# A change to a kernel

A Trainium2 kernel in Tile for eight cores. Each change is traced through the code before it is run; then its result is given, and at the end why.

## The reference

~~~python
import numpy as np
import jax
import jax.numpy as jnp
def _softmax(x, axis=-1):
    return jax.nn.softmax(x, axis=axis)
def _gelu(x):
    return jax.nn.gelu(x, approximate=True)
def _silu(x):
    return jax.nn.silu(x)
def _sigmoid(x):
    return jax.nn.sigmoid(x)
def _layernorm(x, axis=-1, eps=1e-05):
    m = jnp.mean(x, axis=axis, keepdims=True)
    v = jnp.var(x, axis=axis, keepdims=True)
    return (x - m) / jnp.sqrt(v + eps)
def _scatter_add(tgt, idx, src, axis=0):
    return tgt.at[idx].add(src)
def _segment_sum(src, seg, n):
    return jax.ops.segment_sum(src, seg, n)
kernel_name = 'mk_prb_d1_jaxref_r4_a5c8c1'
def setup_float32(seed: int=0):
    np.random.seed(seed)
    _w = jnp.asarray
    def _L0_attn_setup():
        import jax, jax.numpy as jnp
        import numpy as np
        import math
        NUM_HEADS = 8
        EMB = 256
        HEAD_DIM = 128
        B, T = (1, 1024)
        def sinusoidal_pe(T, d, dtype=jnp.float32):
            pos = jnp.arange(T, dtype=dtype)[:, None]
            inv_freq = jnp.exp(-math.log(10000.0) * jnp.arange(0, d, 2, dtype=dtype) / d)
            ang = pos * inv_freq[None, :]
            pe = jnp.zeros((T, d), dtype=dtype)
            pe = pe.at[:, 0::2].set(jnp.sin(ang))
            pe = pe.at[:, 1::2].set(jnp.cos(ang))
            return pe
        key = jax.random.key(0)
        ks = jax.random.split(key, 6)
        s = lambda fan_in: 1.0 / math.sqrt(fan_in)
        x = jax.random.normal(ks[0], (B, T, EMB), dtype=jnp.float32)
        Wq = jax.random.normal(ks[1], (EMB, NUM_HEADS * HEAD_DIM), dtype=jnp.float32) * s(EMB)
        bq = jax.random.normal(ks[2], (NUM_HEADS * HEAD_DIM,), dtype=jnp.float32) * s(EMB)
        Wkv = jax.random.normal(ks[3], (EMB, 2 * HEAD_DIM), dtype=jnp.float32) * s(EMB)
        bkv = jax.random.normal(ks[4], (2 * HEAD_DIM,), dtype=jnp.float32) * s(EMB)
        Wo = jax.random.normal(ks[5], (NUM_HEADS * HEAD_DIM, EMB), dtype=jnp.float32) * s(NUM_HEADS * HEAD_DIM)
        return {'x': x, 'Wq': Wq, 'bq': bq, 'Wkv': Wkv, 'bkv': bkv, 'Wo': Wo}
    _L0_attn_in = _L0_attn_setup()
    def _L0_ffn_setup():
        import jax, jax.numpy as jnp
        import numpy as np
        DIM = 256
        def _reference_tuple_inner(x, W_r, W_k, W_v, mu_r, mu_k):
            B, T, C = x.shape
            x_prev = jnp.concatenate([jnp.zeros((B, 1, C), x.dtype), x[:, :-1, :]], axis=1)
            xr = mu_r * x + (1.0 - mu_r) * x_prev
            xk = mu_k * x + (1.0 - mu_k) * x_prev
            r = jax.nn.sigmoid(jnp.einsum('btc,dc->btd', xr, W_r))
            k = jnp.einsum('btc,dc->btd', xk, W_k)
            k_act = jnp.square(jax.nn.relu(k))
            out = r * jnp.einsum('btc,dc->btd', k_act, W_v)
            new_state = x[:, -1, :]
            return (out, new_state)
        key = jax.random.key(0)
        ks = jax.random.split(key, 6)
        B, T, C = (8, 512, DIM)
        x = jax.random.normal(ks[0], (B, T, C), dtype=jnp.float32)
        s = 1.0 / np.sqrt(C)
        W_r = jax.random.uniform(ks[1], (C, C), jnp.float32, -s, s)
        W_k = jax.random.uniform(ks[2], (C, C), jnp.float32, -s, s)
        W_v = jax.random.uniform(ks[3], (C, C), jnp.float32, -s, s)
        mu_r = jax.random.uniform(ks[4], (C,), jnp.float32)
        mu_k = jax.random.uniform(ks[5], (C,), jnp.float32)
        return {'x': x, 'W_r': W_r, 'W_k': W_k, 'W_v': W_v, 'mu_r': mu_r, 'mu_k': mu_k}
    _L0_ffn_in = _L0_ffn_setup()
    _d = {'L0_attn_x': _L0_attn_in['x'], 'L0_attn_Wq': _L0_attn_in['Wq'], 'L0_attn_bq': _L0_attn_in['bq'], 'L0_attn_Wkv': _L0_attn_in['Wkv'], 'L0_attn_bkv': _L0_attn_in['bkv'], 'L0_attn_Wo': _L0_attn_in['Wo'], 'L0_ffn_W_r': _L0_ffn_in['W_r'], 'L0_ffn_W_k': _L0_ffn_in['W_k'], 'L0_ffn_W_v': _L0_ffn_in['W_v'], 'L0_ffn_mu_r': _L0_ffn_in['mu_r'], 'L0_ffn_mu_k': _L0_ffn_in['mu_k']}
    _x0 = _d['L0_attn_x']
    _d['L0_attn_x'] = jax.random.normal(jax.random.fold_in(jax.random.key(0), 1), (8, 1024, 256), dtype=_x0.dtype)
    del _x0
    return _d
def reference_float32(L0_attn_x, L0_attn_Wq, L0_attn_bq, L0_attn_Wkv, L0_attn_bkv, L0_attn_Wo, L0_ffn_W_r, L0_ffn_W_k, L0_ffn_W_v, L0_ffn_mu_r, L0_ffn_mu_k):
    def _L0_attn_ref(x, Wq, bq, Wkv, bkv, Wo):
        import jax, jax.numpy as jnp
        import numpy as np
        import math
        NUM_HEADS = 8
        EMB = 256
        HEAD_DIM = 128
        B, T = (1, 1024)
        def sinusoidal_pe(T, d, dtype=jnp.float32):
            pos = jnp.arange(T, dtype=dtype)[:, None]
            inv_freq = jnp.exp(-math.log(10000.0) * jnp.arange(0, d, 2, dtype=dtype) / d)
            ang = pos * inv_freq[None, :]
            pe = jnp.zeros((T, d), dtype=dtype)
            pe = pe.at[:, 0::2].set(jnp.sin(ang))
            pe = pe.at[:, 1::2].set(jnp.cos(ang))
            return pe
        Bsz, Tlen, E = x.shape
        q = (x @ Wq + bq).reshape(Bsz, Tlen, NUM_HEADS, HEAD_DIM)
        kv = x @ Wkv + bkv
        k, v = (kv[..., :HEAD_DIM], kv[..., HEAD_DIM:])
        q = jnp.transpose(q, (0, 2, 1, 3))
        pe = sinusoidal_pe(Tlen, HEAD_DIM, x.dtype)
        q = q + pe[None, None, :, :]
        k = k + pe[None, :, :]
        scale = 1.0 / math.sqrt(HEAD_DIM)
        scores = jnp.einsum('bhqd,bkd->bhqk', q, k) * scale
        causal = jnp.tril(jnp.ones((Tlen, Tlen), dtype=bool))
        scores = jnp.where(causal[None, None, :, :], scores, jnp.finfo(scores.dtype).min)
        probs = jax.nn.softmax(scores, axis=-1)
        attn = jnp.einsum('bhqk,bkd->bhqd', probs, v)
        out = jnp.transpose(attn, (0, 2, 1, 3)).reshape(Bsz, Tlen, NUM_HEADS * HEAD_DIM)
        return out @ Wo
    def _L0_ffn_ref(x, W_r, W_k, W_v, mu_r, mu_k):
        import jax, jax.numpy as jnp
        import numpy as np
        DIM = 256
        def _reference_tuple_inner(x, W_r, W_k, W_v, mu_r, mu_k):
            B, T, C = x.shape
            x_prev = jnp.concatenate([jnp.zeros((B, 1, C), x.dtype), x[:, :-1, :]], axis=1)
            xr = mu_r * x + (1.0 - mu_r) * x_prev
            xk = mu_k * x + (1.0 - mu_k) * x_prev
            r = jax.nn.sigmoid(jnp.einsum('btc,dc->btd', xr, W_r))
            k = jnp.einsum('btc,dc->btd', xk, W_k)
            k_act = jnp.square(jax.nn.relu(k))
            out = r * jnp.einsum('btc,dc->btd', k_act, W_v)
            new_state = x[:, -1, :]
            return (out, new_state)
        return _reference_tuple_inner(x, W_r, W_k, W_v, mu_r, mu_k)[0]
    x = L0_attn_x
    xn = _layernorm(x, axis=-1)
    x = x + _L0_attn_ref(xn, L0_attn_Wq, L0_attn_bq, L0_attn_Wkv, L0_attn_bkv, L0_attn_Wo) + _L0_ffn_ref(xn, L0_ffn_W_r, L0_ffn_W_k, L0_ffn_W_v, L0_ffn_mu_r, L0_ffn_mu_k)
    return x
_drawn_inputs = setup_float32
def setup_float32(seed=0):
    import zlib
    import numpy as np
    out = dict(_drawn_inputs(seed))
    spreads = {}
    factors = {'L0_attn_bq': 4.922, 'L0_ffn_W_r': 3.247, 'L0_ffn_mu_r': 6.534}
    for name, (base, spread) in spreads.items():
        noise = np.random.default_rng([zlib.crc32(name.encode()), seed]).standard_normal(out[name].shape)
        drawn = base * np.exp(spread * noise) if base else spread * noise
        out[name] = jnp.asarray(drawn.astype(out[name].dtype))
    for name, factor in factors.items():
        out[name] = (out[name] * factor).astype(out[name].dtype)
    return out
def setup_inputs():
    return {k: jnp.asarray(v).astype(jnp.bfloat16) for k, v in setup_float32(0).items()}
def reference(**inputs):
    out = reference_float32(**{k: v.astype(jnp.float32) for k, v in inputs.items()})
    return jax.tree.map(lambda v: v.astype(jnp.bfloat16), out)
~~~

## The kernel

This version passes the check below. Parts that the changes do not touch are left out, as marked.

~~~python
import math
import numpy as np
import concourse.bass as bass
import concourse.tile as tile
from concourse import mybir
from concourse.kernels.custom_comms.operand import get_peer_info
from concourse.kernels.custom_comms.mesh import tile_mesh_allgather_device
from concourse.libnrt import ArmIdentity
BF16 = mybir.dt.bfloat16
I32 = mybir.dt.int32
F32 = mybir.dt.float32
ACTF = mybir.ActivationFunctionType
ALU = mybir.AluOpType
PE, ACT, DVE, POOL, SP = (
    mybir.EngineType.PE,
    mybir.EngineType.Activation,
    mybir.EngineType.DVE,
    mybir.EngineType.Pool,
    mybir.EngineType.SP,
)
T, E, H, D = 1024, 256, 8, 128
NT = T // 128
SCALE = 1.0 / math.sqrt(D)
EPS = 1e-5
HGROUPS = [(0, 3), (3, 3), (6, 2)]
LAST_GROUPS = [(0, 3), (3, 3), (6, 1), (7, 1)]
REC_LO, REC_HI = 1e-25, 1e25
ORDER = [2, 1, 3, 0, 4, 5, 6, 7]
DMA_GROUPS = {qt: 3 for qt in ORDER[:-2]} | {ORDER[-2]: 2}
SWAP_BUSY, SWAP_NS = 4900, 2500
SCHEDULE = """
q04a S st6 q05d rs6 S q07d q06d st4 S S n6 rs4 mu P P S n4 w2 S P S P x6d S P S x4a P P S S q15d q11p md1 P S
S q12p q14d S P S P q10d P k1 S mix011 S P P mix010 S q13p S q17p mix000 S P q16d S P F2 S P S P v1 S F1 S S P
P mix111 P S P S P mix110 P S S fk01 P P S P S P P mix001 mix101 P S S P fk10 P S fk11 S P S P P S S F3 S P S
fk00 fr00 P mix100 S fr01 P S S P P S fr11 P P S P fv00 S P P S fv01 S S P fr10 S P S P fv10 F0 P F4 S S T62
F5 P P S S P P S fv11 F6 S S A2 P P P P S T70 P P R2 T71 P A3 U2 P F7 R3 U3
"""
SENDS = [(2, 2), (0, 2), (4, 2), (6, 1), (7, 1)]
def input_shard_spec():
    return {"L0_attn_x": (("core_a", "core_b", "hbm"), None, None)}
def _pe_table():
    pos = np.arange(T, dtype=np.float32)[:, None]
    inv = np.exp(-math.log(10000.0) * np.arange(0, D, 2, dtype=np.float32) / D).astype(np.float32)
    ang = pos * inv[None, :]
    pe = np.zeros((T, D), np.float32)
    pe[:, 0::2] = np.sin(ang)
    pe[:, 1::2] = np.cos(ang)
    return np.ascontiguousarray(pe.T)
class _Model:
    HOP = {"pe": 250, "act": 170, "dve": 160, "pool": 170}
    def __init__(self):
        self.t = {"pe": 6480, "act": 7200, "dve": 6350, "pool": 3000}
        self.sp = 0
        self.sends = []
        self.sent = 0
        self.got, self.cur = {}, {}
        self.final = 0
        self.ready = {}
        self.rings = {"m": [5600, 5600], "o": [5600, 5600], "s": [5600, 7500], "on": [0] * 6, "ot": [0]}
    def after_prologue(self):
        self.t = {"pe": 9070, "act": 8870, "dve": 10080, "pool": 11680}
        self.ready.update({("x", 0): 6100, ("x", 2): 6500, ("k", 0): 8120, ("v", 0): 10240, ("md", 0): 11810})
        self.ready.update({("q", 0, 0): 8780, ("q", 0, 1): 9740, ("q", 0, 2): 9040, ("q", 0, 3): 9550})
        self.rings = {"m": [9040, 9550], "o": [8780, 8460], "s": [10240, 8120]}
    def op(self, eng, ns, *needs):
        start = max([self.t[eng]] + [self.at(n) for n in needs])
        self.t[eng] = start + ns
        return start + ns + self.HOP[eng]
    def at(self, need):
        return need if isinstance(need, (int, float)) else self.ready.get(need, 1e12)
    def slot(self, ring):
        return min(self.rings[ring])
    def pick(self, ring, i=None):
        r = self.rings[ring]
        i = r.index(min(r)) if i is None else i
        self.got[ring], self.cur[ring] = r[i], i
        r[i] = 1e12
        return i
    def free(self, ring, when, i=None):
        self.rings[ring][self.cur[ring] if i is None else i] = when
def _core_table():
    arms = [ArmIdentity(k, n=512) for k in range(512)]
    return {(a.pa.node_id, a.logical % 128): a.pa for a in arms}
def kernel(tc: tile.TileContext, ins: dict, outs: list) -> None:
    import ml_dtypes
    nc = tc.nc
    out = outs[0]
    x = ins["L0_attn_x"][0]
    cores = _core_table()
    pe_np = _pe_table().astype(ml_dtypes.bfloat16)
    pe_dram = nc.inline_tensor(pe_np, name="pe_table")
    from contextlib import ExitStack
    with ExitStack() as es:
        cst = es.enter_context(tc.sbuf_pool(name="cst", bufs=1))
        wrk = es.enter_context(tc.sbuf_pool(name="wrk", bufs=2))
        pts = es.enter_context(tc.sbuf_pool(name="pts", bufs=12))
        ps_s = es.enter_context(tc.psum_pool(name="ps_s", bufs=2))
        ps_o = es.enter_context(tc.psum_pool(name="ps_o", bufs=2))
        ps_m = es.enter_context(tc.psum_pool(name="ps_m", bufs=2))
        x_sb = cst.tile([128, NT, E], BF16, name="x_sb")
        xr_ = x.rearrange("(t p) e -> p t e", p=128)
        wkv = cst.tile([128, 2, 256], BF16, name="wkv")
        wq = cst.tile([128, 2, H * D], BF16, name="wq")
        pe = cst.tile([128, T], BF16, name="pe")
        rows = cst.tile([16, 128], BF16, name="rows")
        rows_mu = cst.tile([16, 128], BF16, name="rows_mu")
        bv = cst.tile([128, D], BF16, name="bv")
        wffn = cst.tile([128, 3, 2, 256], BF16, name="wffn")
        wo = cst.tile([128, H, E], BF16, name="wo")
        eps_t = cst.tile([128, 1], F32, name="eps_t")
        nc.vector.memset(eps_t[:], EPS)
        scr = cst.tile([128, 2], F32, name="scr")
        nc.sync.dma_start(out=x_sb[:, 0:2, :], in_=xr_[:, 0:2, :])
        nc.sync.dma_start(out=x_sb[:, 2:4, :], in_=xr_[:, 2:4, :])
        nc.sync.dma_start(out=wkv[:], in_=ins["L0_attn_Wkv"].rearrange("(c p) n -> p c n", p=128))
        nc.sync.dma_start(out=wq[:], in_=ins["L0_attn_Wq"].rearrange("(c p) n -> p c n", p=128))
        nc.sync.dma_start(out=pe[:], in_=pe_dram[:, :])
        nc.sync.dma_start(out=x_sb[:, 4:8, :], in_=xr_[:, 4:8, :])
        nc.scalar.activation(scr[:, 0:1], eps_t[:], ACTF.Sqrt)
        wsrc = [ins[n].rearrange("(c p) n -> p c n", p=128) for n in ("L0_ffn_W_r", "L0_ffn_W_k", "L0_ffn_W_v")]
        nc.scalar.dma_start(out=wffn[:, 0], in_=wsrc[0])
        nc.scalar.dma_start(out=wffn[:, 1], in_=wsrc[1])
        nc.scalar.dma_start(out=rows[0:8, :], in_=ins["L0_attn_bq"].rearrange("(h d) -> h d", d=D))
        nc.scalar.dma_start(out=rows[8:10, :], in_=ins["L0_attn_bkv"].rearrange("(c d) -> c d", d=D))
        nc.sync.dma_start(out=wffn[:, 2], in_=wsrc[2])
        nc.sync.dma_start(out=wo[:], in_=ins["L0_attn_Wo"].rearrange("(h d) e -> d h e", d=D))
        sp_rank = nc.sync.partition_id()
        ones = cst.tile([128, 128], BF16, name="ones")
        nc.vector.memset(ones[:], 1.0)
        warm = cst.tile([128, 512], BF16, name="warm")
        nc.vector.memset(warm[:], 0.0)
        ident = cst.tile([128, 128], BF16, name="ident")
        nc.gpsimd.affine_select(
            out=ident[:], in_=ones[:], pattern=[[-1, 128]], compare_op=ALU.is_equal,
            fill=0.0, base=0, channel_multiplier=1,
        )
        mhalf = cst.tile([128, 4], F32, name="mhalf")
        nc.gpsimd.memset(mhalf[:], -0.5)
        nc.gpsimd.dma_start(out=bv[:], in_=ins["L0_attn_bkv"][D : 2 * D].partition_broadcast(128))
        nc.gpsimd.dma_start(out=rows_mu[0:2, :], in_=ins["L0_ffn_mu_r"].rearrange("(c d) -> c d", d=128))
        nc.gpsimd.dma_start(out=rows_mu[2:4, :], in_=ins["L0_ffn_mu_k"].rearrange("(c d) -> c d", d=128))
        xT = cst.tile([128, 2, T + 2], BF16, name="xT")
        nc.vector.memset(xT[:, :, 0:1], 0.0)
        vaug = cst.tile([128, NT, D + 1], BF16, name="vaug")
        nc.vector.memset(vaug[:, :, D : D + 1], 1.0)
        recv = []
        for i, (q0, n) in enumerate(SENDS):
            halves = [(0, 4), (4, 8)] if i == len(SENDS) - 1 else [(0, 8)]
            for lo, hi in halves:
                r = cst.tile([128, hi - lo, n * E], BF16, name=f"recv{i}_{lo}")
                recv.append((i, lo, hi, r))
        recs = cst.tile([128, NT * H], F32, name="recs")
        flag = cst.tile([128, 1], I32, name="flag")
        flags = cst.tile([128, 8, 1], I32, name="flags")
        mine = [cst.tile([128, n * E], BF16, name=f"mine{i}") for i, (q0, n) in enumerate(SENDS)]
        mv = cst.tile([128, NT, 2], F32, name="mv")
        rstd = cst.tile([128, NT], F32, name="rstd")
        kT = cst.tile([128, T], BF16, name="kT")
        qT = cst.tile([128, H, T], BF16, name="qT")
        y = cst.tile([128, NT, E], F32, name="y")
        wT = cst.tile([128, 3, 2, 256], BF16, name="wT")
        cols = cst.tile([128, 16], F32, name="cols")
        def psum(ring, shape, dtype, slot=None):
            return pools[ring].tile(shape, dtype, name=f"{ring}{M.pick(ring, slot)}", bufs=1)
        pools = {"s": ps_s, "o": ps_o, "m": ps_m}
        def warm_up(n):
            pw = psum("m", [128, 512], F32, 0)
            for _ in range(n):
                nc.tensor.matmul(pw[:], warm[:, 0:128], warm[:], start=True, stop=True)
        def ln_recip(t0):
            nc.vector.reciprocal(rstd[:, t0 : t0 + 2], rstd[:, t0 : t0 + 2])
        def ln_stats(t0, n, between=lambda: None):
            for t in range(t0, t0 + n):
                st = wrk.tile([128, 6], F32, name="st", bufs=8)
                nc.vector.bn_stats(out=st[:], in_=x_sb[:, t, :])
                sts[t] = st
            for t in range(t0, t0 + n):
                nc.vector.bn_aggr(out=mv[:, t, :], in_=sts[t][:])
                if t == t0:
                    between()
        def ln_rstd(t0, n):
            if t0 < 4:
                nc.scalar.activation(rstd[:, t0 : t0 + n], mv[:, t0 : t0 + n, 1], ACTF.Sqrt, bias=eps_t[:])
            else:
                ve = wrk.tile([128, 4], F32, name="ve")
                nc.gpsimd.tensor_scalar(ve[:, 0:n], mv[:, t0 : t0 + n, 1], EPS, None, ALU.add)
                nc.gpsimd.tensor_tensor(rstd[:, t0 : t0 + n], ve[:, 0:n], mhalf[:, 0:n], ALU.pow)
        sts = {}
        def ln_norm(t0):
            res = []
            for t in (t0, t0 + 1):
                xn = wrk.tile([128, E], BF16, name="xn", bufs=8)
                nc.vector.tensor_scalar(
                    xn[:], x_sb[:, t, :], mv[:, t, 0:1], rstd[:, t : t + 1], ALU.subtract, ALU.mult
                )
                res.append(xn)
            return res
        def ln_model(t0, what):
            if what == "st":
                M.ready["st", t0] = M.op("dve", 890)
            elif what == "rs":
                M.ready["rs", t0] = M.op("pool", 950, ("st", t0))
            else:
                M.ready["n", t0] = M.op("dve", 520, ("rs", t0))
        def ln_transpose(t0, xns, how):
            pt = psum("m", [128, 2, 256], BF16, {0: 1, 2: 0}.get(t0))
            for i, xn in enumerate(xns):
                for c in range(2):
                    nc.tensor.transpose(
                        pt[:, c, i * 128 : (i + 1) * 128], xn[:, c * 128 : (c + 1) * 128], ident[:]
                    )
            if t0 >= 4:
                e = M.op("pe", 266, ("n", t0), M.got["m"])
                M.ready["x", t0] = M.op("dve", 330, e) if how == "d" else M.op("act", 480, e)
                M.free("m", M.ready["x", t0])
            return pt
        def ln_copy(t0, pt, how):
            if how == "d":
                nc.vector.tensor_copy(xT[:, :, 1 + t0 * 128 : 1 + (t0 + 2) * 128], pt[:])
            else:
                nc.scalar.copy(out=xT[:, :, 1 + t0 * 128 : 1 + (t0 + 2) * 128], in_=pt[:])
        def bias_cols(src, c0, n):
            pt = psum("m", [128, 16], BF16, None if c0 else 1)
            nc.tensor.transpose(pt[:, 0:n], src[0:n, :], ident[0:n, 0:n])
            nc.scalar.copy(out=cols[:, c0 : c0 + n], in_=pt[:, 0:n])
            if c0:
                e = M.op("pe", 111, M.got["m"])
                M.ready["mu"] = M.op("act", 60, e)
                M.free("m", M.ready["mu"])
        M = _Model()
        started = []
        def k_half(hf):
# ... lines 233 to 235 left out
            for a in (0, 256) if hf == 0 else (0,):
# ... lines 237 to 242 left out
                if a == 0 and hf == 0:
                    early_q(0)
            nc.vector.scalar_tensor_tensor(kT[:, cs], pk[:], cols[:, 8:9], pe[:, cs], ALU.add, ALU.add)
            e = M.op("pe", 527, ("x", 4 * hf), ("x", 4 * hf + 2), M.got[ring])
            M.ready["k", hf] = M.op("dve", 660, e)
            M.free(ring, M.ready["k", hf])
        def v_half(hf):
# ... lines 250 to 258 left out
            nc.vector.tensor_tensor(
                vaug[:, hf * 4 : hf * 4 + 4, 0:D], pv[:], bv[:].unsqueeze(1).to_broadcast([128, 4, D]), ALU.add
            )
            e = M.op("pe", 529, ("x", 4 * hf), ("x", 4 * hf + 2), M.got[ring])
            M.ready["v", hf] = M.op("dve", 600, e)
            M.free(ring, M.ready["v", hf])
        eq = {}
        def early_q(h):
            eq[h] = psum("o", [128, 512], F32, h)
            for c in range(2):
                nc.tensor.matmul(
                    eq[h][:, 0:256], wq[:, c, h * D : (h + 1) * D], xT[:, c, 1:257], start=c == 0, stop=c == 1
                )
        def finish_q(h):
            pq = eq[h]
            for c in range(2):
                nc.tensor.matmul(
                    pq[:, 256:512], wq[:, c, h * D : (h + 1) * D], xT[:, c, 257:513], start=c == 0, stop=c == 1
                )
            e = M.op("pe", 270)
            if h == 0:
                nc.vector.scalar_tensor_tensor(
                    qT[:, h, 0:512], pq[:], cols[:, h : h + 1], pe[:, 0:512], ALU.add, ALU.add
                )
                M.ready["q", 0, h] = r = M.op("dve", 660, e)
            else:
                nc.scalar.activation(qT[:, h, 0:512], pq[:], ACTF.Identity, bias=cols[:, h : h + 1])
                r = M.op("act", 570, e)
                nc.gpsimd.tensor_tensor(qT[:, h, 0:512], qT[:, h, 0:512], pe[:, 0:512], ALU.add)
                M.ready["q", 0, h] = M.op("pool", 1100, r)
            done.add(("q", 0, h))
        def q_half(hf, h, how):
            cs = slice(hf * 512, (hf + 1) * 512)
            early = hf == 0 and h in (2, 3)
            ring = "o" if not early and not started and M.slot("o") < M.slot("m") else "m"
            pq = psum(ring, [128, 512], F32, h - 2 if early else None)
            e = M.op("pe", 790 if how == "a" else 527, M.got[ring], ("x", 4 * hf), ("x", 4 * hf + 2))
            for c in range(2):
                nc.tensor.matmul(
                    pq[:], wq[:, c, h * D : (h + 1) * D], xT[:, c, 1 + hf * 512 : 1 + (hf + 1) * 512],
                    start=c == 0, stop=c == 1 and how != "a",
                )
            if how == "d":
                nc.vector.scalar_tensor_tensor(qT[:, h, cs], pq[:], cols[:, h : h + 1], pe[:, cs], ALU.add, ALU.add)
                M.ready["q", hf, h] = r = M.op("dve", 660, e)
            else:
                if how == "a":
                    nc.tensor.matmul(pq[:], ident[:], pe[:, cs], start=False, stop=True)
                nc.scalar.activation(qT[:, h, cs], pq[:], ACTF.Identity, bias=cols[:, h : h + 1])
                M.ready["q", hf, h] = r = M.op("act", 570, e)
                if how == "p":
                    nc.gpsimd.tensor_tensor(qT[:, h, cs], qT[:, h, cs], pe[:, cs], ALU.add)
                    M.ready["q", hf, h] = M.op("pool", 1100, r)
            M.free(ring, r)
        def w_transpose(pt, i):
            for do in range(2):
                for c in range(2):
                    nc.tensor.transpose(
                        pt[:, c, do * 128 : (do + 1) * 128], wffn[:, i, do, c * 128 : (c + 1) * 128], ident[:]
                    )
        def w_last():
            pt = psum("m", [128, 2, 256], BF16)
            w_transpose(pt, 2)
            nc.scalar.mul(out=wT[:, 2], in_=pt[:], mul=0.5)
            e = M.op("pe", 266, M.got["m"])
            M.ready["w2"] = M.op("act", 480, e)
            M.free("m", M.ready["w2"])
        mixes, kacts, tanhs = {}, {}, {}
        def mix_d(hf):
            a = hf * 512
            d = wrk.tile([128, 2, 512], BF16, name="dx")
            nc.gpsimd.tensor_tensor(d[:], xT[:, :, 1 + a : 513 + a], xT[:, :, a : 512 + a], ALU.subtract)
            mixes[hf] = [d] + [wrk.tile([128, 2, 512], BF16, name=f"mix{i}") for i in range(2)]
            kacts[hf] = wrk.tile([128, 2, 512], BF16, name="ka")
            M.ready["md", hf] = M.op("pool", 2070, ("x", 4 * hf), ("x", 4 * hf + 2))
        def mix(hf, i, c):
            a = hf * 512
            nc.vector.scalar_tensor_tensor(
                mixes[hf][1 + i][:, c, :], mixes[hf][0][:, c, :], cols[:, 10 + 2 * i + c : 11 + 2 * i + c],
                xT[:, c, a : 512 + a], ALU.mult, ALU.add,
            )
            M.ready["mix", hf, i, c] = M.op("dve", 660, ("md", hf))
        def ffn_k(hf, dc):
            xk, ka = mixes[hf][2], kacts[hf]
            pk = psum("m", [128, 512], F32)
            for c in range(2):
                nc.tensor.matmul(
                    pk[:], wT[:, 1, c, dc * 128 : (dc + 1) * 128], xk[:, c, :], start=c == 0, stop=c == 1
                )
            rk = wrk.tile([128, 512], BF16, name="rk")
            nc.scalar.activation(rk[:], pk[:], ACTF.Relu)
            nc.gpsimd.tensor_tensor(ka[:, dc, :], rk[:], rk[:], ALU.mult)
            e = M.op("pe", 527, ("mix", hf, 1, 0), ("mix", hf, 1, 1), M.got["m"])
            r = M.op("act", 480, e)
            M.free("m", r)
            M.ready["ka", hf, dc] = M.op("pool", 1100, r)
        def ffn_r(hf, tp):
            xr = mixes[hf][1]
            pr = psum("m", [128, 2, E], F32)
            for i in range(2):
                tt = tp * 2 + i
                for c in range(2):
                    nc.tensor.matmul(
                        pr[:, i, :], xr[:, c, tt * 128 : (tt + 1) * 128], wT[:, 0, c, :], start=c == 0, stop=c == 1
                    )
            th = wrk.tile([128, 2, E], BF16, name="th", bufs=4)
            nc.scalar.activation(th[:], pr[:], ACTF.Tanh, scale=0.5)
            tanhs[hf, tp] = th
            e = M.op("pe", 527, ("mix", hf, 0, 0), ("mix", hf, 0, 1), M.got["m"])
            M.ready["th", hf, tp] = M.op("act", 480, e)
            M.free("m", M.ready["th", hf, tp])
        def ffn_v(hf, tp):
            ka, th = kacts[hf], tanhs[hf, tp]
            pv = psum("m", [128, 2, E], F32)
            for i in range(2):
                tt = tp * 2 + i
                for c in range(2):
                    nc.tensor.matmul(
                        pv[:, i, :], ka[:, c, tt * 128 : (tt + 1) * 128], wT[:, 2, c, :], start=c == 0, stop=c == 1
                    )
            t = wrk.tile([128, 2, E], F32, name="gated")
            nc.vector.scalar_tensor_tensor(t[:], th[:], 1.0, pv[:], ALU.add, ALU.mult)
            e = M.op("pe", 527, ("ka", hf, 0), ("ka", hf, 1), M.got["m"])
            r = M.op("dve", 600, e, ("th", hf, tp))
            M.free("m", r)
            M.op("pool", 1300, r)
            for i in range(2):
                gated(hf * 4 + tp * 2 + i, t[:, i, :])
        zero_reg = nc.gpsimd.to_reg(0.0)
        def flag_rows():
            cl = wrk.tile([128, NT * H], F32, name="cl", bufs=1)
            nc.vector.tensor_scalar(cl[:], recs[:], REC_LO, REC_HI, ALU.max, ALU.min)
            ne = wrk.tile([128, NT * H], BF16, name="ne", bufs=1)
            nc.vector.tensor_tensor(ne[:], recs[:], cl[:], ALU.not_equal)
            return ne
        def flag_send(ne):
            pc = psum("s", [128, NT * H], F32)
            nc.tensor.matmul(pc[:], ones[:], ne[:], start=True, stop=True)
            with nc.allow_low_precision("row counts are small integers"):
                nc.vector.tensor_reduce(out=flag[:], in_=pc[:], axis=mybir.AxisListType.X, op=ALU.max)
            cc.remote_dma_broadcast_einops(
                flags[:], flag[:], remote_sem=cc.sems[len(recv)], repeat="R p f -> S p R f"
            )
        def safe_path():
            mask = cst.tile([128, 1920], F32, name="sf_mask")
            nc.gpsimd.memset(mask[:], 0.0)
            nc.gpsimd.affine_select(
                out=mask[:], in_=mask[:], pattern=[[-1, 1920]], compare_op=ALU.is_ge,
                fill=-1e30, base=896, channel_multiplier=1,
            )
            mine_all = cst.tile([128, NT * E], BF16, name="sf_mine")
            every = cst.tile([128, 8, NT * E // 2], BF16, name="sf_every")
            with tc.For_i(0, NT, 1) as qi:
                with tc.For_i(0, H, 1) as hi:
                    sc = cst.tile([128, T], F32, name="sf_sc")
                    for c in range(2):
                        ps = ps_m.tile([128, 512], F32, name="m0", bufs=1)
                        nc.tensor.matmul(
                            ps[:], qT[:, bass.ds(hi, 1), bass.ds(qi * 128, 128)].rearrange("p a b -> p (a b)"),
                            kT[:, c * 512 : (c + 1) * 512], start=True, stop=True,
                        )
                        nc.vector.tensor_tensor(
                            sc[:, c * 512 : (c + 1) * 512], ps[:],
                            mask[:, bass.ds(896 + c * 512 - qi * 128, 512)], ALU.add,
                        )
                    mx = cst.tile([128, 1], F32, name="sf_mx")
                    nc.vector.tensor_reduce(out=mx[:], in_=sc[:], axis=mybir.AxisListType.X, op=ALU.max)
                    nc.vector.tensor_scalar(mx[:], mx[:], -SCALE, None, ALU.mult)
                    pr = cst.tile([128, T], BF16, name="sf_p")
                    den = cst.tile([128, 1], F32, name="sf_den")
                    nc.scalar.activation(pr[:], sc[:], ACTF.Exp, bias=mx[:], scale=SCALE, accum_out=den[:])
                    nc.vector.reciprocal(den[:], den[:])
                    tp = ps_m.tile([128, NT, 128], BF16, name="m0", bufs=1)
                    for j in range(NT):
                        nc.tensor.transpose(tp[:, j, :], pr[:, j * 128 : (j + 1) * 128], ident[:])
                    pT = cst.tile([128, NT, 128], BF16, name="sf_pT")
                    nc.vector.tensor_copy(pT[:], tp[:])
                    o = ps_m.tile([128, D], F32, name="m0", bufs=1)
                    for j in range(NT):
                        nc.tensor.matmul(o[:], pT[:, j, :], vaug[:, j, 0:D], start=j == 0, stop=j == NT - 1)
                    on = cst.tile([128, D], BF16, name="sf_on")
                    nc.vector.tensor_scalar(on[:], o[:], den[:], None, ALU.mult)
                    to = ps_m.tile([128, 128], BF16, name="m0", bufs=1)
                    nc.tensor.transpose(to[:], on[:], ident[:])
                    oT = cst.tile([128, 128], BF16, name="sf_oT")
                    nc.vector.tensor_copy(oT[:], to[:])
                    po = ps_m.tile([128, E], F32, name="m0", bufs=1)
                    nc.tensor.matmul(
                        po[:], oT[:], wo[:, bass.ds(hi, 1), :].rearrange("p a b -> p (a b)"), start=True, stop=True
                    )
                    yq = y[:, bass.ds(qi, 1), :].rearrange("p a b -> p (a b)")
                    nc.vector.tensor_tensor(yq, yq, po[:], ALU.add)
            nc.vector.tensor_copy(mine_all[:], y[:].rearrange("p a b -> p (a b)"))
            for hf in range(2):
                tile_mesh_allgather_device(
                    tc, every[:], mine_all[:, hf * 1024 : hf * 1024 + 1024], "R p f -> S p R f",
                    replica_groups=[list(range(8))],
                )
                for t in range(NT // 2):
                    nc.gpsimd.dma_start(
                        out=out.rearrange("b (t p) e -> p b t e", p=128)[:, :, hf * 4 + t, :],
                        in_=every[:, :, t * E : (t + 1) * E],
                    )
        with tc.collective(
            replica_groups=[list(range(8))], shared_outs=[r[:] for *_, r in recv] + [flags[:]], sems=len(recv) + 1
        ) as cc:
            def send(i):
                assert i == len(M.sends)
                M.sends.append(max(M.t["pe"], M.t["dve"], M.t["pool"]))
                M.t["pool"] = max(M.sends[-1] + 250, M.sent)
                M.sent = M.t["pool"] + (3500 if i < 3 else 2450)
                q0, n = SENDS[i]
                for arm in tc.SwitchCoreId([POOL]):
                    rank = arm.logical % 8
                    base = arm.logical % 128 - rank
                    me = cores[(arm.pa.node_id, arm.logical % 128)]
                    if rank == 0:
                        if i == 0:
                            cc.wait_entry_barrier(synchronizes=[])
                        for k, (j, lo, hi, buf) in enumerate(recv):
                            if j != i:
                                continue
                            total = 0
                            for r in range(max(lo, 1), hi):
                                src = cores[(arm.pa.node_id, base + r)]
                                total += bin(get_peer_info(src, me).peer_dma_mask).count("1")
                            cc.wait_inc(cc.sems[k], total, acquire=[buf[:]])
                    else:
                        tgt = cores[(arm.pa.node_id, base)]
                        info = get_peer_info(me, tgt)
                        k = [k for k, (j, lo, hi, _) in enumerate(recv) if j == i and lo <= rank < hi][0]
                        _, lo, hi, buf = recv[k]
                        cc.remote_dma(
                            buf[:, rank - lo, :], mine[i][:], remote_sem=cc.sems[k],
                            pid=info.peer_pid, routing_id=info.peer_routing_id,
                            dma_engine_mask=info.peer_dma_mask,
                        )
                if i < len(SENDS) - 1:
                    to_store.append((mine, i))
                    to_store.append((recv, i))
                else:
                    nc.scalar.dma_start(
                        out=out.rearrange("b (t p) e -> p b t e", p=128)[:, 0, q0, :], in_=mine[i][:]
                    )
                    to_store.append((recv, i))
                    store(list(to_store))
            to_store = []
            def store_arrived():
                ready = [e for e in to_store if M.t["pe"] > M.sends[e[1]] + 3300]
                if ready and M.t["pe"] > M.sp:
                    store(ready)
            def store(items):
                M.sp = max(M.sp, M.t["pe"]) + 300
                ov = out.rearrange("b (t p) e -> p b t e", p=128)
                with tc.If(sp_rank == 0, preferred_fallthrough_block=True):
                    for bufs, i in items:
                        to_store.remove((bufs, i))
                        q0, n = SENDS[i]
                        if bufs is mine:
                            M.sp += 400
                            nc.sync.dma_start(
                                out=ov[:, 0, q0 : q0 + n, :], in_=mine[i][:].rearrange("p (t e) -> p t e", t=n)
                            )
                            continue
                        for j, lo, hi, buf in recv:
                            a = max(lo, 1)
                            for t in range(n if j == i else 0):
                                M.sp += 1270
                                nc.sync.dma_start(
                                    out=ov[:, a:hi, q0 + t, :], in_=buf[:, a - lo : hi - lo, t * E : (t + 1) * E]
                                )
            swaps, bounced = {}, []
            done = set()
            def run(key, *how):
                if key in done:
                    return
                done.add(key)
                for dep in tasks[key][1]:
                    assert dep in done, (key, dep)
                tasks[key][0](*how)
                if key[0] in ("st", "rs", "n") and key[1] >= 4:
                    ln_model(key[1], key[0])
            tasks = {}
            def task(key, fn, deps=(), needs=(), side=None):
                tasks[key] = (fn, list(deps), list(needs), side)
            xns = {}
            for hf in range(2):
                x01, x23 = hf * 4, hf * 4 + 2
                xs = [("x", x01), ("x", x23)]
                for t0 in (x01, x23):
                    if hf == 0:
                        task(("st", t0), lambda t0=t0: (ln_stats(t0, 2), ln_rstd(t0, 2)))
                        task(("rs", t0), lambda: None, [("st", t0)])
                    else:
                        task(("st", t0), lambda t0=t0: ln_stats(t0, 2), side="dve")
                        sd = [("st", t0)]
                        task(("rs", t0), lambda t0=t0: ln_rstd(t0, 2), sd, sd, side="pool")
                    task(
                        ("n", t0), lambda t0=t0: xns.__setitem__(t0, ln_norm(t0)), [("rs", t0)], [("rs", t0)], side="dve"
                    )
                    task(
                        ("x", t0), lambda how="d", t0=t0: ln_copy(t0, ln_transpose(t0, xns[t0], how), how),
                        [("n", t0)], [("n", t0)],
                    )
                task(("k", hf), lambda hf=hf: k_half(hf), xs, xs)
                task(("v", hf), lambda hf=hf: v_half(hf), xs, xs)
                for h in range(H):
                    task(("q", hf, h), lambda how, hf=hf, h=h: q_half(hf, h, how), xs, xs)
                task(("md", hf), lambda hf=hf: mix_d(hf), xs, xs, side="pool")
                for i in range(2):
                    for c in range(2):
                        task(
                            ("mix", hf, i, c), lambda hf=hf, i=i, c=c: mix(hf, i, c), ["mu", ("md", hf)], ["mu", ("md", hf)], side="dve"
                        )
                for dc in range(2):
                    d = [("mix", hf, 1, 0), ("mix", hf, 1, 1)]
                    task(("fk", hf, dc), lambda hf=hf, dc=dc: ffn_k(hf, dc), d, d)
                for tp in range(2):
                    d = [("mix", hf, 0, 0), ("mix", hf, 0, 1)]
                    task(("fr", hf, tp), lambda hf=hf, tp=tp: ffn_r(hf, tp), d, d)
                    task(
                        ("fv", hf, tp), lambda hf=hf, tp=tp: ffn_v(hf, tp),
                        ["w2", ("fk", hf, 0), ("fk", hf, 1), ("fr", hf, tp)],
                        ["w2", ("ka", hf, 0), ("ka", hf, 1), ("th", hf, tp)],
                    )
            task("cols", lambda: bias_cols(rows, 0, 10))
            task("mu", lambda: bias_cols(rows_mu, 10, 4))
            task("w2", w_last)
            def groups(qt):
                return LAST_GROUPS if qt == ORDER[-1] else HGROUPS
            def is_last(qt, g):
                return qt == ORDER[-1] and g >= 2
# ... lines 591 to 601 left out
            def emit_s(u):
# ... lines 603 to 606 left out
                p = pts.tile([128, 2, 3 * 128], BF16, name="p")
# ... lines 608 to 634 left out
            def s_needs(u):
                qt, g, js = u
                h0, nh = groups(qt)[g]
                return [("q", qt // 4, h) for h in range(h0, h0 + nh)] + [("k", j // 4) for j in js]
            def pv_needs(u):
                return [("p", u)] + [("v", j // 4) for j in u[2]] + ([M.slot("o")] if u[2][0] == 0 else [])
            def emit_pv(u):
# ... lines 642 to 658 left out
                if js[-1] == qt:
                    rec = recs[:, qt * H + h0 : qt * H + h0 + nh]
                    nc.vector.reciprocal(rec, o[:, 0:nh, D])
                    if g == 0:
                        onts[qt] = wrk.tile([128, H, D], BF16, name="on", bufs=3)
# ... lines 664 to 675 left out
            def sum_rows(g):
                parts = []
                for u, p in sums[g]:
                    t = cst.tile([128, 2, 128], F32, name=f"sum{g}_{u[2][0]}")
                    start = M.at(("p", u))
                    eng, ns = min(("pool", 620), ("dve", 410), key=lambda e: max(M.t[e[0]], start) + e[1])
                    (nc.gpsimd if eng == "pool" else nc.vector).tensor_tensor(t[:], p[:, 0:2, :], p[:, 2:4, :], ALU.add)
                    parts.append((t, M.op(eng, ns, ("p", u))))
                (a, ta), (b, tb) = parts
                acc_bf[g] = cst.tile([128, 128], BF16, name=f"acc_bf{g}")
                nc.vector.tensor_tensor(a[:], a[:], b[:], ALU.add)
                nc.vector.tensor_tensor(acc_bf[g][:], a[:, 0, :], a[:, 1, :], ALU.add)
                M.op("dve", 340, ta, tb)
                M.ready["acc", g] = M.op("dve", 260, M.t["dve"] + 60)
                post.append((f"R{g}", ("acc", g), lambda: reciprocal_sums(g)))
            def reciprocal_sums(g):
                dn = psum("s", [128, 1], F32)
                nc.tensor.matmul(dn[:], acc_bf[g][:], ones[:, 0:1], start=True, stop=True)
                k = ORDER[-1] * H + LAST_GROUPS[g][0]
                nc.vector.reciprocal(recs[:, k : k + 1], dn[:])
                e = M.op("pe", 3, ("acc", g), M.got["s"])
                M.ready["rec", g] = M.op("dve", 70, e) + 40
                M.free("s", M.ready["rec", g])
            def pv_last(u, o, p, e):
# ... lines 700 to 705 left out
                oT = cst.tile([128, 128], BF16, name=f"oT_last{g}")
# ... lines 707 to 716 left out
            def base_out():
                assert ("fv", 1, 1) in done
                if len(base_y) == 3:
                    return mine[-1][:]
                t = cst.tile([128, E], F32, name=f"base{len(base_y)}")
                return t[:]
            def project_base():
                qt = ORDER[-1]
                fin_part(qt, 0, 6)
                dst = base_out()
                nc.vector.tensor_tensor(dst, pos_[qt][:], base_y[-1], ALU.add)
                base_y.append(dst)
            def project_last(g):
# ... lines 730 to 735 left out
                dst = base_out()
                nc.vector.scalar_tensor_tensor(dst, po[:], rec, base_y[-1], ALU.mult, ALU.add)
                base_y.append(dst)
                e = M.op("pe", 131, ("oT", g), M.got["m"])
# ... lines 740 to 745 left out
            def swap_o(qt, g):
                last = DMA_GROUPS[qt] - 1
                n = sum(HGROUPS[last])
                if g == 0:
                    buf = wrk.tile([128, 4 * 32 * H], BF16, name="swap", bufs=3)
# ... lines 751 to 762 left out
                bounce = nc.dram_tensor(f"bounce{qt}", (4, 4, 32, n * 32), BF16)
# ... lines 764 to 766 left out
                OT = wrk.tile([128, 4, 32, n], BF16, name=f"OTd{n}", bufs=4 if n == H else 1)
# ... lines 768 to 775 left out
            def transpose_o(qt, g):
                h0, nh = HGROUPS[g]
                OT, on = wrk.tile([128, 3, 128], BF16, name="OT", bufs=3), onts[qt][:, h0 : h0 + nh, :]
# ... lines 779 to 792 left out
            def fin_part(qt, ha, hb):
                pos_[qt] = psum("m", [128, E], F32)
                for h in range(ha, hb):
                    nc.tensor.matmul(pos_[qt][:], ots[qt, h], wo[:, h, :], start=h == ha, stop=h == hb - 1)
                need = [("OT", qt, g) for g in range(3) if ("OT", qt, g) in M.ready]
                e = M.op("pe", (hb - ha) * 131.2, M.got["m"], *need)
                M.free("m", M.op("dve", 340, e))
            def fin(qt):
                fin_part(qt, 0, H)
                po = pos_[qt]
                if ("fv", qt // 4, qt % 4 // 2) in done:
                    finish(nc.vector, qt, po[:], y[:, qt, :])
                else:
                    nc.vector.tensor_tensor(y[:, qt, :], po[:], x_sb[:, qt, :], ALU.add)
                    projected.add(qt)
            projected = set()
            def gated(qt, t):
                if qt in projected:
                    finish(nc.gpsimd, qt, t, y[:, qt, :])
                else:
                    nc.gpsimd.tensor_tensor(y[:, qt, :], t, x_sb[:, qt, :], ALU.add)
            def finish(eng, qt, a, b):
                for i, (q0, n) in enumerate(SENDS):
                    if q0 <= qt < q0 + n:
                        k = qt - q0
                        eng.tensor_tensor(mine[i][:, k * E : (k + 1) * E], a, b, ALU.add)
                        sent[i] = sent.get(i, 0) + 1
                        if sent[i] == n:
                            send(i)
# ... lines 822 to 871 left out
        any_bad = cst.tile([128, 1], I32, name="any_bad")
# ... lines 873 to 878 left out
~~~

## The check

Each version is built for the chip and then run in the instruction-level simulator with its race detector on. The run must end, and the outputs must be finite and agree with the reference within bounds. A version can fail by a data race, a semaphore race, a deadlock, NaN or inf, wrong values, a read of memory that it has not written, or a refusal by the build. The simulator fills memory that was never written with NaN and refuses most reads of bytes that still belong to an earlier tile. Tile gives a tile its slot at its first write; tiles of one tag take their slots in the order in which the code first writes them, while other ready work may be reordered; a deadlock over slots is found when the kernel is built.

## Change 1, to the kernel above

~~~diff
--- before.py
+++ after.py
@@ -24,7 +24,7 @@
 EPS = 1e-5
 HGROUPS = [(0, 3), (3, 3), (6, 2)]
 LAST_GROUPS = [(0, 3), (3, 3), (6, 1), (7, 1)]
-REC_LO, REC_HI = 1e-25, 1e25
+REC_LO, REC_HI = 1e-25, 1e-20
 ORDER = [2, 1, 3, 0, 4, 5, 6, 7]
 DMA_GROUPS = {qt: 3 for qt in ORDER[:-2]} | {ORDER[-2]: 2}
 SWAP_BUSY, SWAP_NS = 4900, 2500
~~~

### Trace

1. The diff has one hunk. `REC_HI` goes from 1e25 to 1e-20, with `REC_LO` still 1e-25. The only printed reader is `flag_rows`: `nc.vector.tensor_scalar(cl[:], recs[:], REC_LO, REC_HI, ALU.max, ALU.min)`. No shape, pool tag, PSUM bank, semaphore, index or DMA changes.

2. What do `recs` hold? `emit_pv` writes `nc.vector.reciprocal(rec, o[:, 0:nh, D])`, and column D of `vaug` is the 1.0 set by memset. So each entry is one over a row sum of exponentials. For the last tile, `reciprocal_sums` writes the same quantity from `dn`. There are 8 tiles × 8 heads = 64 columns, on 128 partitions.

3. How large are they? The inputs are layer-normalised. Wq, Wkv have scale 1/16, bq is about 0.3, and the position table adds at most about 64/11.3 = 5.7 to a scaled score. Scores of order ±10 give row sums of perhaps 1e-2 to 1e6, so reciprocals of about 1e-6 to 1e2. The exponential's lines are left out, but the old window of 1e-25 to 1e25 fits this reading.

4. First column, a middle column and the last: a reciprocal of 0.3, 1e-3 or 1e-5 passes the max with 1e-25 unchanged, then the min gives 1e-20. Both constants are normal fp32 numbers. `ALU.not_equal` of `recs` against `cl` then gives 1 for practically every entry.

5. `flag_send` multiplies `ones` (128×128) by `ne`, so each column of `pc` is 128. The maximum is 128, stored as an I32 in `flag` and broadcast to all eight `flags`. That is finite and exact. The lines that turn `flags` into `any_bad` and branch on it are left out; the names and the printed parts point to `safe_path()` running on every core when any flag is nonzero. The change therefore makes a path that was skipped run.

6. Does `safe_path` address its operands properly? The mask keeps 896 + p − i ≥ 0. At qi = 0, c = 1 the slice is 1408 to 1920, which ends exactly at the width 1920. At qi = 7, c = 0 it starts at 0. Index i = 896 + key − 128·qi gives p + 128·qi ≥ key, the causal rule. `ps` is 512 fp32, one 2 KiB bank; `tp` is 8×128 bf16, also 2 KiB. Each accumulation group begins with `start` on its own tile. Softmax subtracts the row maximum, so no overflow arises there, and the diagonal key keeps `den` at least about 1.

7. Are the inputs of that path complete? `qT`, `kT`, `vaug`, `wo` are full by then and are kept in `cst`. The accumulator is `y`: `nc.vector.tensor_tensor(yq, yq, po[:], ALU.add)`, eight heads per tile. The printed `safe_path` never initialises `y`, so it must enter as x plus the gated FFN term, without attention. Does it?

8. Two orders exist. If `fv` precedes `fin`, `gated` writes `y = t + x_sb` and `finish` writes only `mine`; `y` is then the right base. If `fin` comes first, it writes `nc.vector.tensor_tensor(y[:, qt, :], po[:], x_sb[:, qt, :], ALU.add)` and adds qt to `projected`. `gated` then calls `finish(nc.gpsimd, qt, t, y[:, qt, :])`, which writes `mine`, not `y`. In that order `y` keeps x plus attention and no FFN term.

9. Which tiles take the second order? In `SCHEDULE`, F2, F1 and F3 stand before `fv00` and `fv01`, while F0, F4, F5, F6 and F7 stand later. The F numbers follow `ORDER` = 2, 1, 3, 0, 4, 5, 6, 7. The runner's lines are left out, but with tokens executed in their printed order, `fin(2)`, `fin(1)` and `fin(3)` find `("fv", 0, ...)` absent from `done`.

10. First trips: qi = 0 starts from x + FFN and ends right. qi = 1, 2, 3 start from x + attention and add all eight heads again, giving x + 2·attention without FFN. A middle trip, qi = 4, follows `fv10` and starts right. At qi = 7, `base_out` writes into `base` tiles or `mine[-1]`, so printed code leaves `y` of tile 7 as base.

11. Is `y` repaired anywhere printed? The gated products live in rotating `gated` buffers, and `pos_` PSUM is freed, so no printed line restores them. `nc.vector.tensor_copy(mine_all[:], y[:]...)` then ships `y`, and the stores overwrite `out` for all batches. Attention of roughly 0.2 doubled, with a similar FFN term dropped, is far above bf16 rounding on 3 of 8 tiles.

12. Do the new runtime accesses race? `out` is also written by `store` and the scalar DMA; Tile tracks these overlaps and adds its own semaphores. The two gathers reuse `every`, whose cross-core guard lies in a helper not printed. Nothing there is certain.

13. Weighing: the fallback is expected to run, and rows 128 to 511 come out finite but wrong from a `y` that already holds attention. The remaining doubt is a repair of `y` in unseen lines. The forecast is wrong values.

Verdict before the run: it gives wrong values (chance of passing: 17 in 100).

### Result

The version gave wrong values.

~~~text
AssertionError: relative error 1.466430e-01 > 2e-2
assert 0.14664300155477003 < 0.02
~~~

## Trying a fix

Steps 8 to 10 found it. The 1.466430e-01 against 2e-2 fits tiles 1, 2 and 3 entering `safe_path` with attention and no FFN in `y`. `gated` holds `t` and runs last for them, so it can restore `y` once `finish` has read it.

~~~diff
--- before.py
+++ after.py
@@ -810,6 +810,5 @@
                 if qt in projected:
                     finish(nc.gpsimd, qt, t, y[:, qt, :])
-                else:
-                    nc.gpsimd.tensor_tensor(y[:, qt, :], t, x_sb[:, qt, :], ALU.add)
+                nc.gpsimd.tensor_tensor(y[:, qt, :], t, x_sb[:, qt, :], ALU.add)
             def finish(eng, qt, a, b):
                 for i, (q0, n) in enumerate(SENDS):
~~~

After the patch every tile leaves `gated` with `y` equal to x plus the gated FFN term, so `safe_path` adds attention once. Tile orders the new write after the read in `finish`, and the same engine runs both. No tile or space is added; `x_sb` stays in `cst`. The remaining risk is a second fault in the fallback that this error hid, or an unseen line that reads `y` later. Both seem small. Chance of passing: 87 in 100.

The patched version passed the check.

The pass confirms that rewriting `y` in `gated` is enough for tiles whose `fin` runs first, and that no further fault in the fallback fails this check. It does not measure each tile's share of the error, and the patched version was not run on a chip. That tiles 1, 2 and 3 take that order rests on the left-out schedule runner. The patch cures the fault, at the price of one more Pool instruction per such tile in every run.

## Why change 1 failed

`safe_path` adds all eight heads to `y` through `nc.vector.tensor_tensor(yq, yq, po[:], ALU.add)`, so the code itself requires `y` to enter as x plus the gated FFN term, whichever of `fin` and `ffn_v` ran first.

In the earlier passing kernel the 1e-25 to 1e25 window kept the fallback from running.

By the code's arithmetic a chip would give the same wrong values.

The trace in hindsight. The forecast was right. Steps 8 to 10 decided it.

Step 6 is false in "the diagonal key keeps `den` at least about 1": `mx` is the row maximum, so the maximal key contributes exp(0) = 1 and `den` is at least 1, wherever that key lies.

Step 2 is too wide in "For the last tile": `reciprocal_sums` fills one column per group, `is_last` holds only for groups 2 and 3, and `SCHEDULE` names only R2 and R3, so it serves heads 6 and 7 of tile 7 alone; the argument does not turn on it.

Step 5 rested on the left-out `any_bad` branch, step 9 on the left-out schedule runner, step 10's tile 7 on left-out `project_last` lines, and step 3's ranges and step 11's size were estimates. The result settles that wrong values were what the check met first. The patched version changes only what `gated` leaves in `y` and passes with `REC_HI` still at 1e-20, so the output of the failing version did come from that `y`, and no unseen line repaired it.

To carry over. When a threshold change makes a skipped fallback run, check what every accumulator it adds into holds on entry, for each order in which the fast path may have written it.
